# A change to a kernel

A Trainium2 kernel in raw Bass. Each change is traced through the code before it is run; then its result is given, and at the end why.

## The inputs

From the reference program:

~~~python
kernel_name = 'mk_conv_attn_hybrid_d2_conv_nchw512_r4_565495'
~~~

The reference program's inputs, by name, type and shape:

~~~text
x: float32 [8, 128, 16, 16]
L0_conv_wq: float32 [64, 128]
L0_conv_bq: float32 [64]
L0_conv_wk: float32 [64, 128]
L0_conv_bk: float32 [64]
L0_conv_wv: float32 [128, 128]
L0_conv_wkm: float32 [1, 128]
L0_conv_bkm: float32 [1]
L0_conv_gamma: float32 [1]
L1_attn_q_w: float32 [128, 128]
L1_attn_q_b: float32 [128]
L1_attn_k_w: float32 [128, 128]
L1_attn_k_b: float32 [128]
L1_attn_v_w: float32 [128, 128]
L1_attn_v_b: float32 [128]
L1_attn_out_w: float32 [128, 128]
L1_attn_out_b: float32 [128]
L1_ffn_router_w: float32 [128, 8]
L1_ffn_w1: float32 [8, 128, 256]
L1_ffn_w2: float32 [8, 256, 128]
L1_ffn_w3: float32 [8, 128, 256]
~~~

## The kernel

This version passes the check below.

~~~python
from contextlib import ExitStack
import numpy as np
import concourse.bass as bass
from concourse import mybir
ALU = mybir.AluOpType
ACT = mybir.ActivationFunctionType
AX = mybir.AxisListType
F32 = mybir.dt.float32
BF16 = mybir.dt.bfloat16
I32 = mybir.dt.int32
U32 = mybir.dt.uint32
P = 128
B = 8
N = 256
T = N // P
NT = B * T
TOKENS = B * N
PROJ = 64
H = 8
D = P // H
E = 8
F = 256
FK = F // P
TOP_K = 2
LN_EPS = 1e-5
DEN_EPS = 1e-6
CAP = TOKENS + P
DUMMY = E * CAP
BLOCKS = TOP_K * TOKENS // P + E - 1
ROW = P + 2
W_COL, DEST_COL = P, P + 1
SKIP = 1 << 20
READ = 8
RING = 12
PARTS = 6
XBT, GATE, HID, WBS = 4, 3, 4, 3
BANKS_XBT, BANKS_GU, BANKS_YB = (0, 1), (3, 4, 6), (2, 5)
(BANK_CQK, BANK_CV, BANK_SIM, BANK_PT, BANK_CO, BANK_XT, BANK_QK, BANK_V, BANK_AT, BANK_Y, BANK_X2T, BANK_LOG,
 BANK_RANK) = 0, 2, 1, 0, 2, 3, 4, 5, 3, 5, 7, 7, 7
BANK_SC = 6
WARM_MATMULS = 16
SPLIT_FROM = 3
STEPS = B + 12
C_ID = 0
C_COS = C_ID + P
C_EXPERT = C_COS + B * H
C_ECAP = C_EXPERT + E
C_HALF = C_ECAP + E
C_TURN = C_HALF + T
C_TURN_ROW = C_TURN + 1
C_END = C_TURN_ROW + 1
V_QB, V_KB, V_CQB, V_CKB, V_GAMMA, V_END = range(6)
T_ROW, T_EXPERT = range(2)
def constants():
    f = np.zeros((P, C_END), np.float32)
    f[:, C_ID:C_ID + P] = np.eye(P)
    for gap in range(B):
        for h in range(H):
            f[h * D:(h + 1) * D, C_COS + gap * H + h] = np.cos(np.pi / 2 * gap / B)
    f[:, C_EXPERT:C_EXPERT + E] = np.arange(E)
    f[:, C_ECAP:C_ECAP + E] = np.arange(E) * CAP
    f[:, C_HALF:C_HALF + T] = -0.5
    f[:, C_TURN] = np.arange(P)
    f[:, C_TURN_ROW] = np.arange(P) * P
    before = np.triu(np.ones((P, P), np.float32), 1)
    both = np.concatenate([before, np.ones((P, P), np.float32)], axis=1)
    dest = (np.arange(TOP_K)[None, None, :] * TOKENS + np.arange(P)[:, None, None] * NT
            + np.arange(NT)[None, :, None])
    return f, both, dest.reshape(P, NT * TOP_K).astype(np.int32)
def hybrid_block(nc, x_ch, x_tok, w_conv, w_lin, w_router, w13, w2, vecs, bias_rows, cst_f, cst_tri, cst_dest,
                 out):
    ctx = ExitStack()
    with ctx:
        def sb(name, shape, dt=F32):
            return ctx.enter_context(nc.sbuf_tensor(name, shape, dt))
        def sem(name):
            return ctx.enter_context(nc.semaphore(name))
        rows_x = nc.dram_tensor("rows_x", [E * CAP + P, ROW], F32, kind="Internal").ap()
        rows_y = nc.dram_tensor("rows_y", [TOP_K * TOKENS, P], F32, kind="Internal").ap()
        X = sb("X", [P, B, N])
        XT = sb("XT", [P, B, T, P])
        WC = sb("WC", [P, 2 * (PROJ + 1) + P])
        WL = sb("WL", [P, 4 * P])
        WR = sb("WR", [P, E])
        W13 = sb("W13", [P, E * 2 * F])
        W2 = sb("W2", [P, E * FK * P])
        VEC = sb("VEC", [P, V_END])
        BR = sb("BR", [65, 2 * P])
        CF = sb("CF", [P, C_END])
        TRI32 = sb("TRI32", [P, 2 * P])
        TRI = sb("TRI", [P, 2 * P], BF16)
        DEST = sb("DEST", [P, NT * TOP_K], I32)
        wq, wk, wv = WC[:, 0:PROJ + 1], WC[:, PROJ + 1:2 * PROJ + 2], WC[:, 2 * PROJ + 2:]
        lq, lk, lv, lo = (WL[:, n * P:(n + 1) * P] for n in range(4))
        ident = CF[:, C_ID:C_ID + P]
        b_part = [sb(f"b_part{n}", [65, 2 * P], BF16) for n in range(3)]
        b_rest = [sb(f"b_rest{n}", [65, 2 * P]) for n in range(2)]
        BIAS = sb("BIAS", [65, 2 * P], BF16)
        ONES = sb("ONES", [65, P], BF16)
        vb_row, ob_row = BIAS[:, 0:P], BIAS[:, P:2 * P]
        cqb8 = sb("cqb8", [PROJ + 1, 1])
        warm = sb("warm", [PROJ + 1, 1])
        cq = sb("cq", [PROJ + 1, 2, N])
        ck = sb("ck", [PROJ + 1, 2, N])
        cv = sb("cv", [P, 2, T, P])
        nmax = sb("nmax", [P, 2, T])
        rsum = sb("rsum", [P, 2, T])
        rinv = sb("rinv", [P, 2, T])
        gsc = sb("gsc", [P, 2, T])
        prob = sb("prob", [P, 2, T, N])
        probT = sb("probT", [P, 2, T, N])
        t1 = sb("t1", [P, B, T, P])
        st1 = sb("st1", [P, 2, T, 6])
        mv1 = sb("mv1", [P, 2, T, 2])
        ve1 = sb("ve1", [P, 2, T])
        rs1 = sb("rs1", [P, 2, T])
        xn = sb("xn", [P, 2, T, P])
        xnT = sb("xnT", [P, 2, N])
        qT = sb("qT", [P, 2, N])
        kT = sb("kT", [P, B, N])
        vt = sb("vt", [P, B, T * P])
        qk = sb("qk", [P, 2, B, N])
        den = sb("den", [P, 2, T * H])
        denm = sb("denm", [P, 2, T * H])
        dinv = sb("dinv", [P, 2, T * H])
        sco = sb("sco", [P, 2, B, T * H])
        num = sb("num", [P, 2, B, T * P])
        attT = sb("attT", [P, 2, N])
        t2 = sb("t2", [P, NT, P])
        st2 = sb("st2", [P, 2, T, 6])
        mv2 = sb("mv2", [P, 2, T, 2])
        ve2 = sb("ve2", [P, 2, T])
        rs2 = sb("rs2", [P, 2, T])
        xrow = sb("xrow", [P, NT, TOP_K, ROW])
        x2T = sb("x2T", [P, 2, N])
        top = sb("top", [P, 2, T, 8])
        topi = sb("topi", [P, 2, T, 8], U32)
        gap = sb("gap", [P, 2, T])
        eg = sb("eg", [P, 2, T])
        eg1 = sb("eg1", [P, 2, T])
        wfirst = sb("wfirst", [P, 2, T])
        mask = sb("mask", [P, 2, T * TOP_K, E])
        hits = sb("hits", [P, 2, T, E], BF16)
        seen = sb("seen", [P, NT + 1, E], BF16)
        base = sb("base", [P, 2, T, E])
        where = sb("where", [P, 2, T * TOP_K, E])
        slot = sb("slot", [P, NT * TOP_K], I32)
        cnt = sb("cnt", [P, E])
        up = sb("up", [P, E], I32)
        nbi = sb("nbi", [P, E], I32)
        nblk = sb("nblk", [P, E])
        one8 = sb("one8", [P, E])
        ends = sb("ends", [P, E])
        past = sb("past", [BLOCKS, E])
        skipped = sb("skipped", [BLOCKS, E])
        exp_f = sb("exp_f", [BLOCKS, 1])
        first_f = sb("first_f", [BLOCKS, 1])
        rel_f = sb("rel_f", [BLOCKS, 1])
        row_f = sb("row_f", [BLOCKS, 1])
        steer = sb("steer", [BLOCKS, 2])
        table = sb("table", [2, BLOCKS], I32)
        pad = sb("pad", [P, CAP // P, ROW])
        xb = sb("xb", [P, RING, ROW])
        xbT = sb("xbT", [P, XBT, P])
        gate = sb("gate", [P, GATE, F])
        hid = sb("hid", [P, HID, F])
        WB = sb("WB", [P, WBS, 2 * F])
        yb = sb("yb", [P, RING, P])
        y1, y2 = (num[:, n, :, :].rearrange("p j (t d) -> p (j t) d", t=T) for n in range(2))
        ps = ctx.enter_context(nc.psum_tensor("ps", [P, 8, 512], F32))
        bank = lambda n: ps[:, n, :]
        ps_cqk = bank(BANK_CQK).rearrange("p (a n) -> p a n", a=2)
        ps_cv = bank(BANK_CV)[:, 0:T * P].rearrange("p (t c) -> p t c", t=T)
        ps_sim = bank(BANK_SIM).rearrange("p (t n) -> p t n", t=T)
        ps_pT = bank(BANK_PT).rearrange("p (k m) -> p k m", k=T)
        ps_co = bank(BANK_CO)[:, 0:T * P].rearrange("p (t c) -> p t c", t=T)
        ps_xT = bank(BANK_XT)[:, 0:N]
        ps_qk = bank(BANK_QK).rearrange("p (a n) -> p a n", a=2)
        ps_v = bank(BANK_V)[:, 0:T * P].rearrange("p (t c) -> p t c", t=T)
        ps_sc = bank(BANK_SC)[:, 0:B * T * H].rearrange("p (j g) -> p j g", j=B)
        ps_aT = bank(BANK_AT)[:, 0:N]
        ps_y = bank(BANK_Y)[:, 0:T * P].rearrange("p (t c) -> p t c", t=T)
        ps_x2T = bank(BANK_X2T)[:, 0:N]
        ps_log = bank(BANK_LOG)[:, 0:T * E].rearrange("p (t e) -> p t e", t=T)
        ps_rank = bank(BANK_RANK)[:, 0:T * E].rearrange("p (t e) -> p t e", t=T)
        ps_cnt = bank(7)[:, N + 2 * T * E:N + 2 * T * E + E]
        ps_table = bank(7)[0:2, N + 2 * T * E + E:N + 2 * T * E + E + BLOCKS]
        ps_xbT = [bank(n)[:, 0:P] for n in BANKS_XBT]
        ps_yb = [bank(n)[:, 0:P] for n in BANKS_YB]
        ps_warm = bank(5)[:, 0:2 * P]
        ps_gu = [bank(n) for n in BANKS_GU]
        ld_conv = sem("ld_conv")
        ld_x = [sem(f"ld_x{i}") for i in range(B)]
        ld_vec = sem("ld_vec")
        ld_bias = sem("ld_bias")
        ld_tri = sem("ld_tri")
        ld_dest = sem("ld_dest")
        ld_lin = sem("ld_lin")
        ld_cst = sem("ld_cst")
        ld_w13 = sem("ld_w13")
        bias_ready = sem("bias_ready")
        tri_ready = sem("tri_ready")
        cqb_ready = sem("cqb_ready")
        dest_ready = sem("dest_ready")
        pad_ready = sem("pad_ready")
        cqk_done = sem("cqk_done")
        cqk_read = sem("cqk_read")
        cv_done = sem("cv_done")
        cv_read = sem("cv_read")
        sim_done = sem("sim_done")
        max_done = sem("max_done")
        exp_done = sem("exp_done")
        pT_done = sem("pT_done")
        pT_read = sem("pT_read")
        co_done = sem("co_done")
        t1_done = sem("t1_done")
        ve1_done = sem("ve1_done")
        rs1_done = sem("rs1_done")
        xn_done = sem("xn_done")
        xT_done = sem("xT_done")
        xT_read = sem("xT_read")
        lqk_done = sem("lqk_done")
        lqk_read = sem("lqk_read")
        lv_done = sem("lv_done")
        lv_read = sem("lv_read")
        qk_done = sem("qk_done")
        sc_done = sem("sc_done")
        sco_done = sem("sco_done")
        num_done = sem("num_done")
        aT_done = sem("aT_done")
        aT_read = sem("aT_read")
        y_done = sem("y_done")
        t2_done = sem("t2_done")
        gsc_done = sem("gsc_done")
        ve2_done = sem("ve2_done")
        rs2_done = sem("rs2_done")
        xrow_done = sem("xrow_done")
        x2T_done = sem("x2T_done")
        x2T_read = sem("x2T_read")
        log_done = sem("log_done")
        gap_done = sem("gap_done")
        eg_done = sem("eg_done")
        w_done = sem("w_done")
        hits_done = sem("hits_done")
        rank_done = sem("rank_done")
        slot_done = sem("slot_done")
        scattered = sem("scattered")
        cnt_done = sem("cnt_done")
        steer_done = sem("steer_done")
        table_turned = sem("table_turned")
        table_done = sem("table_done")
        rows_blank = sem("rows_blank")
        rinv_done = sem("rinv_done")
        den_done = sem("den_done")
        denm_done = sem("denm_done")
        dinv_done = sem("dinv_done")
        eg1_done = sem("eg1_done")
        wfirst_done = sem("wfirst_done")
        mask_done = sem("mask_done")
        base_done = sem("base_done")
        where_done = sem("where_done")
        st1_done = sem("st1_done")
        mv1_done = sem("mv1_done")
        st2_done = sem("st2_done")
        mv2_done = sem("mv2_done")
        top_done = sem("top_done")
        topi_done = sem("topi_done")
        dve = sem("dve")
        xb_loaded = [sem(f"xb_loaded{n}") for n in range(RING)]
        xbT_done = sem("xbT_done")
        xbT_read = sem("xbT_read")
        gu_done = sem("gu_done")
        gate_done = sem("gate_done")
        hid_done = sem("hid_done")
        wb_done = sem("wb_done")
        yb_done_pe = sem("yb_done_pe")
        yb_done = sem("yb_done")
        yb_stored = [sem(f"yb_stored{n}") for n in range(RING)]
        y1_loaded = [sem(f"y1_loaded{n}") for n in range(PARTS)]
        y2_loaded = [sem(f"y2_loaded{n}") for n in range(PARTS)]
        sum_done = sem("sum_done")
        out_stored = sem("out_stored")
        block = ctx.enter_context(nc.Block())
        rows_y_v = rows_y.rearrange("(c p t) d -> c p t d", c=TOP_K, p=P)
        def halves(i):
            return ((0, i + 1),) if i < SPLIT_FROM else ((0, (i + 1) // 2), ((i + 1) // 2, i + 1))
        def pieces(n):
            return sum(len(halves(i)) for i in range(n))
        def run_step(step, *stages):
            for stage, lag, *which in stages:
                if 0 <= step - lag < B:
                    stage(step - lag, *which)
        def table_reader(eng, line, most):
            sets = [[eng.alloc_register(f"line{line}_{half}_{n}") for n in range(READ)] for half in range(2)]
            def read(s):
                held = sets[s // READ % 2]
                if s % READ == 0:
                    m = min(READ, BLOCKS - s)
                    eng.reg_load(held[0:m], table[line:line + 1, s:s + m])
                return eng.snap(held[s % READ], min_val=0, max_val=most)
            return read
        @block.sync
        def _(sp):
            sp.dma_start(X[:, 0, :], x_ch[:, 0, :]).then_inc(ld_x[0], 16)
            sp.dma_start(WC[:, :], w_conv).then_inc(ld_conv, 16)
            sp.dma_start(VEC[:, :], vecs).then_inc(ld_vec, 16)
            sp.dma_start(CF[:, :], cst_f).then_inc(ld_cst, 16)
            sp.dma_start(XT[:, 0, :, :], x_tok[:, 0, :, :]).then_inc(ld_x[0], 16)
            sp.dma_start(BR[:, :], bias_rows).then_inc(ld_bias, 16)
            sp.dma_start(WL[:, :], w_lin).then_inc(ld_lin, 16)
            sp.dma_start(WR[:, :], w_router).then_inc(ld_lin, 16)
            sp.dma_start(TRI32[:, :], cst_tri).then_inc(ld_tri, 16)
            sp.dma_start(DEST[:, :], cst_dest).then_inc(ld_dest, 16)
            for i in range(1, B):
                sp.dma_start(X[:, i, :], x_ch[:, i, :]).then_inc(ld_x[i], 16)
                sp.dma_start(XT[:, i, :, :], x_tok[:, i, :, :]).then_inc(ld_x[i], 16)
            sp.dma_start(W13[:, :], w13).then_inc(ld_w13, 16)
            sp.dma_start(W2[:, :], w2).then_inc(ld_w13, 16)
            sp.wait_ge(pad_ready, 2)
            for e in range(E):
                sp.dma_start(rows_x[e * CAP:(e + 1) * CAP, :].rearrange("(p k) d -> p k d", p=P), pad[:, :, :])\
                  .then_inc(rows_blank, 16)
            sp.dma_start(rows_x[DUMMY:DUMMY + P, :], pad[:, 0, :]).then_inc(rows_blank, 16)
            sp.wait_ge(table_done, 1)
            first_row = table_reader(sp, T_ROW, DUMMY)
            row = first_row(0)
            sp.wait_ge(scattered, 16 * NT * TOP_K)
            for s in range(BLOCKS):
                if s >= RING:
                    sp.wait_ge(xbT_done, s - RING + 1)
                    sp.wait_ge(yb_stored[s % RING], 16 * (s // RING))
                sp.dma_start(xb[:, s % RING, :], rows_x[bass.ds(row, P), :]).then_inc(xb_loaded[s % RING], 16)
                if s + 1 < BLOCKS:
                    row = first_row(s + 1)
            for n in range(RING):
                sp.wait_ge(yb_stored[n], 16 * len(range(n, BLOCKS, RING)))
            for q in range(PARTS):
                a, b = q * NT // PARTS, (q + 1) * NT // PARTS
                sp.dma_start(y1[:, a:b, :], rows_y_v[0, :, a:b, :]).then_inc(y1_loaded[q], 16)
                sp.dma_start(y2[:, a:b, :], rows_y_v[1, :, a:b, :]).then_inc(y2_loaded[q], 16)
            for q in range(PARTS):
                a, b = q * NT // PARTS, (q + 1) * NT // PARTS
                sp.wait_ge(sum_done, q + 1)
                sp.dma_start(out[:, a:b, :], y2[:, a:b, :]).then_inc(out_stored, 16)
            sp.wait_ge(out_stored, 16 * PARTS)
        @block.gpsimd
        def _(pool):
            pool.memset(pad[:, :, 0:DEST_COL], 0.0).then_inc(pad_ready, 1)
            pool.memset(pad[:, :, DEST_COL:ROW].bitcast(I32), SKIP).then_inc(pad_ready, 1)
            pool.wait_ge(ld_dest, 16)
            pool.tensor_copy(xrow[:, :, :, DEST_COL].bitcast(I32).rearrange("p t c -> p (t c)"),
                             DEST[:, :]).then_inc(dest_ready, 1)
            def rstd_lin(i):
                pool.wait_ge(ve1_done, i + 1)
                if i >= 2:
                    pool.wait_ge(xn_done, 2 * (i - 1))
                pool.tensor_tensor(rs1[:, i % 2, :], ve1[:, i % 2, :], CF[:, C_HALF:C_HALF + T], ALU.pow).then_inc(rs1_done, 1)
            def rstd_ffn(i):
                pool.wait_ge(ve2_done, i + 1)
                if i >= 2:
                    pool.wait_ge(xrow_done, 2 * (i - 1))
                pool.tensor_tensor(rs2[:, i % 2, :], ve2[:, i % 2, :], CF[:, C_HALF:C_HALF + T], ALU.pow).then_inc(rs2_done, 1)
            def scatter(i, t):
                pool.wait_ge(slot_done, i + 1)
                pool.wait_ge(w_done, 2 * (i + 1))
                pool.wait_ge(xrow_done, 2 * (i + 1))
                if i == 0 and t == 0:
                    pool.wait_ge(dest_ready, 1)
                    pool.wait_ge(rows_blank, 16 * (E + 1))
                for c in range(TOP_K):
                    g = (i * T + t) * TOP_K + c
                    pool.indirect_dma_start(rows_x, bass.IndirectOffsetOnAxis(ap=slot[:, g:g + 1], axis=0),
                                            xrow[:, i * T + t, c, :], None, bounds_check=DUMMY + P - 1,
                                            oob_is_err=False).then_inc(scattered, 16)
            for step in range(STEPS):
                run_step(step, (scatter, 9, 0), (scatter, 9, 1), (rstd_lin, 2), (rstd_ffn, 6))
            last_row = pool.to_reg(TOP_K * TOKENS - 1)
            for s in range(BLOCKS):
                n = s % RING
                pool.wait_ge(yb_done, s + 1)
                pool.indirect_dma_start(
                    rows_y, bass.IndirectOffsetOnAxis(ap=xb[:, n, DEST_COL:ROW].bitcast(I32), axis=0),
                    yb[:, n, :], None, bounds_check=last_row, oob_is_err=False).then_inc(yb_stored[n], 16)
        @block.scalar
        def _(act):
            act.wait_ge(ld_vec, 16)
            act.mul(cqb8[:, :], VEC[0:PROJ + 1, V_CQB:V_CQB + 1], PROJ ** -0.5).then_inc(cqb_ready, 1)
            def conv_qk(i):
                b = i % 2
                act.wait_ge(cqk_done, i + 1)
                if i == 0:
                    act.wait_ge(cqb_ready, 1)
                if i >= 2:
                    act.wait_ge(sim_done, i - 1)
                act.activation(cq[:, b, :], ps_cqk[0:PROJ + 1, 0, :], ACT.Identity, bias=cqb8[:, :],
                               scale=PROJ ** -0.5).then_inc(cqk_read, 1)
                act.activation(ck[:, b, :], ps_cqk[0:PROJ + 1, 1, :], ACT.Identity,
                               bias=VEC[0:PROJ + 1, V_CKB:V_CKB + 1]).then_inc(cqk_read, 1)
            def conv_v(i):
                act.wait_ge(cv_done, i + 1)
                if i >= 2:
                    act.wait_ge(co_done, i - 1)
                act.activation(cv[:, i % 2, :, :], ps_cv, ACT.Copy).then_inc(cv_read, 1)
            def conv_exp(i):
                b = i % 2
                act.wait_ge(max_done, i + 1)
                if i >= 2:
                    act.wait_ge(pT_done, i - 1)
                    act.wait_ge(gsc_done, i - 1)
                for t in range(T):
                    act.activation(prob[:, b, t, :], ps_sim[:, t, :], ACT.Exp, bias=nmax[:, b, t:t + 1],
                                   accum_out=rsum[:, b, t:t + 1]).then_inc(exp_done, 1)
            def conv_pT(i):
                act.wait_ge(pT_done, i + 1)
                if i >= 2:
                    act.wait_ge(co_done, i - 1)
                act.activation(probT[:, i % 2, :, :], ps_pT, ACT.Copy).then_inc(pT_read, 1)
            def lin_xT(i):
                act.wait_ge(xT_done, i + 1)
                if i >= 2:
                    act.wait_ge(lv_done, i - 1)
                act.activation(xnT[:, i % 2, :], ps_xT, ACT.Copy).then_inc(xT_read, 1)
            def lin_qk(i):
                act.wait_ge(lqk_done, i + 1)
                if i >= 2:
                    act.wait_ge(qk_done, pieces(i - 1))
                act.activation(qT[:, i % 2, :], ps_qk[:, 0, :], ACT.Relu, bias=VEC[:, V_QB:V_QB + 1]).then_inc(lqk_read, 1)
                act.activation(kT[:, i, :], ps_qk[:, 1, :], ACT.Relu, bias=VEC[:, V_KB:V_KB + 1]).then_inc(lqk_read, 1)
            def lin_v(i):
                act.wait_ge(lv_done, i + 1)
                act.activation(vt[:, i, :].rearrange("p (t c) -> p t c", t=T), ps_v, ACT.Copy).then_inc(lv_read, 1)
            def lin_aT(i):
                act.wait_ge(aT_done, i + 1)
                if i >= 2:
                    act.wait_ge(y_done, i - 1)
                act.activation(attT[:, i % 2, :], ps_aT, ACT.Copy).then_inc(aT_read, 1)
            def route_xT(i):
                act.wait_ge(x2T_done, i + 1)
                if i >= 2:
                    act.wait_ge(log_done, i - 1)
                act.activation(x2T[:, i % 2, :], ps_x2T, ACT.Copy).then_inc(x2T_read, 1)
            def route_exp(i):
                act.wait_ge(gap_done, i + 1)
                if i >= 2:
                    act.wait_ge(w_done, 2 * (i - 1))
                act.activation(eg[:, i % 2, :], gap[:, i % 2, :], ACT.Exp).then_inc(eg_done, 1)
            for step in range(STEPS):
                run_step(step, (route_xT, 8), (conv_qk, 1), (lin_qk, 4), (conv_v, 1), (lin_v, 5), (lin_aT, 6), (conv_pT, 2),
                         (lin_xT, 3), (route_exp, 8), (conv_exp, 1))
            act.activation(warm[:, :], cqb8[:, :], ACT.Silu)
            def turned_x(s):
                act.wait_ge(xbT_done, s + 1)
                if s >= XBT:
                    act.wait_ge(gu_done, s - XBT + 1)
                act.activation(xbT[:, s % XBT, :], ps_xbT[s % 2], ACT.Copy).then_inc(xbT_read, 1)
            def silu(s):
                act.wait_ge(gu_done, s + 1)
                if s >= GATE:
                    act.wait_ge(hid_done, s - GATE + 1)
                act.activation(gate[:, s % GATE, :], ps_gu[s % 3][:, 0:F], ACT.Silu).then_inc(gate_done, 1)
            for s in range(-2, BLOCKS):
                if s + 2 < BLOCKS:
                    turned_x(s + 2)
                if 0 <= s + 1 < BLOCKS:
                    silu(s + 1)
        @block.tensor
        def _(pe):
            bank_users = {}
            def bank_free(bank_number, read, count):
                if bank_number in bank_users:
                    pe.wait_ge(*bank_users[bank_number])
                bank_users[bank_number] = (read, count)
            def conv_proj_qk(i):
                if i == 0:
                    pe.wait_ge(ld_conv, 16)
                pe.wait_ge(ld_x[i], 32)
                bank_free(BANK_CQK, cqk_read, 2 * (i + 1))
                pe.matmul(ps_cqk[0:PROJ + 1, 0, :], wq, X[:, i, :], start=True, stop=True)
                pe.matmul(ps_cqk[0:PROJ + 1, 1, :], wk, X[:, i, :], start=True, stop=True).then_inc(cqk_done, 1)
            def conv_proj_v(i):
                pe.wait_ge(ld_x[i], 32)
                bank_free(BANK_CV, cv_read, i + 1)
                for t in range(T):
                    last = pe.matmul(ps_cv[:, t, :], X[:, i, t * P:(t + 1) * P], wv, start=True, stop=True)
                last.then_inc(cv_done, 1)
            def conv_scores(i):
                b = i % 2
                pe.wait_ge(cqk_read, 2 * (i + 1))
                bank_free(BANK_SIM, exp_done, 2 * (i + 1))
                for t in range(T):
                    last = pe.matmul(ps_sim[:, t, :], cq[:, b, t * P:(t + 1) * P], ck[:, b, :], start=True, stop=True)
                last.then_inc(sim_done, 1)
            def conv_turn(i):
                if i == 0:
                    pe.wait_ge(ld_cst, 16)
                pe.wait_ge(exp_done, 2 * (i + 1))
                bank_free(BANK_PT, pT_read, i + 1)
                for k in range(T):
                    for t in range(T):
                        last = pe.transpose(ps_pT[:, k, t * P:(t + 1) * P], prob[:, i % 2, t, k * P:(k + 1) * P], ident)
                last.then_inc(pT_done, 1)
            def conv_out(i):
                b = i % 2
                pe.wait_ge(pT_read, i + 1)
                pe.wait_ge(cv_read, i + 1)
                bank_free(BANK_CO, t1_done, 2 * (i + 1))
                for t in range(T):
                    for k in range(T):
                        last = pe.matmul(ps_co[:, t, :], probT[:, b, k, t * P:(t + 1) * P], cv[:, b, k, :],
                                         start=(k == 0), stop=(k == T - 1))
                last.then_inc(co_done, 1)
            def lin_turn(i):
                pe.wait_ge(xn_done, 2 * (i + 1))
                bank_free(BANK_XT, xT_read, i + 1)
                for t in range(T):
                    last = pe.transpose(ps_xT[:, t * P:(t + 1) * P], xn[:, i % 2, t, :], ident)
                last.then_inc(xT_done, 1)
            def lin_proj_qk(i):
                if i == 0:
                    pe.wait_ge(ld_lin, 32)
                    pe.wait_ge(bias_ready, 1)
                pe.wait_ge(xT_read, i + 1)
                bank_free(BANK_QK, lqk_read, 2 * (i + 1))
                pe.matmul(ps_qk[:, 0, :], lq, xnT[:, i % 2, :], start=True, stop=True)
                pe.matmul(ps_qk[:, 1, :], lk, xnT[:, i % 2, :], start=True, stop=True).then_inc(lqk_done, 1)
            def lin_proj_v(i):
                pe.wait_ge(xT_read, i + 1)
                bank_free(BANK_V, lv_read, i + 1)
                for t in range(T):
                    pe.matmul(ps_v[:, t, :], xnT[:, i % 2, t * P:(t + 1) * P], lv, start=True, stop=False)
                    last = pe.matmul(ps_v[:, t, :], ONES[:, :], vb_row, start=False, stop=True)
                last.then_inc(lv_done, 1)
            def lin_scores(i, share):
                if share >= len(halves(i)):
                    return
                first, end = halves(i)[share]
                pe.wait_ge(qk_done, pieces(i) + share + 1)
                if i >= 1:
                    pe.wait_ge(sco_done, i)
                for j in range(first, end):
                    heads = CF[:, C_COS + (i - j) * H:C_COS + (i - j + 1) * H]
                    for t in range(T):
                        last = pe.matmul(ps_sc[:, j, t * H:(t + 1) * H], qk[:, i % 2, j, t * P:(t + 1) * P], heads,
                                         start=True, stop=True)
                if end == i + 1:
                    last.then_inc(sc_done, 1)
            def lin_out_turn(i):
                bank_free(BANK_AT, aT_read, i + 1)
                for share, (first, end) in enumerate(halves(i)):
                    pe.wait_ge(num_done, pieces(i) + share + 1)
                    for t in range(T):
                        for j in range(first, end):
                            last = pe.matmul(ps_aT[:, t * P:(t + 1) * P], num[:, i % 2, j, t * P:(t + 1) * P], ident,
                                             start=(j == 0 and t == 0), stop=(j == i), is_transpose=True,
                                             skip_group_check=True)
                last.then_inc(aT_done, 1)
            def lin_out(i):
                pe.wait_ge(aT_read, i + 1)
                bank_free(BANK_Y, t2_done, i + 1)
                for t in range(T):
                    pe.matmul(ps_y[:, t, :], attT[:, i % 2, t * P:(t + 1) * P], lo, start=True, stop=False)
                    last = pe.matmul(ps_y[:, t, :], ONES[:, :], ob_row, start=False, stop=True)
                last.then_inc(y_done, 1)
            def route_turn(i):
                pe.wait_ge(xrow_done, 2 * (i + 1))
                bank_free(BANK_X2T, x2T_read, i + 1)
                for t in range(T):
                    last = pe.transpose(ps_x2T[:, t * P:(t + 1) * P], xrow[:, i * T + t, 0, 0:P], ident)
                last.then_inc(x2T_done, 1)
            def route_logits(i):
                pe.wait_ge(x2T_read, i + 1)
                bank_free(BANK_LOG, topi_done, 2 * (i + 1))
                for t in range(T):
                    last = pe.matmul(ps_log[:, t, :], x2T[:, i % 2, t * P:(t + 1) * P], WR[:, :], start=True, stop=True)
                last.then_inc(log_done, 1)
            def route_rank(i):
                pe.wait_ge(hits_done, 3 * (i + 1))
                bank_free(BANK_RANK, base_done, i + 1)
                pe.wait_ge(tri_ready, 1)
                for t in range(T):
                    pe.matmul(ps_rank[:, t, :], TRI[:, 0:P], hits[:, i % 2, t, :], start=True, stop=False)
                    last = pe.matmul(ps_rank[:, t, :], TRI[:, P:2 * P], seen[:, i * T + t, :], start=False, stop=True)
                last.then_inc(rank_done, 1)
            for step in range(STEPS):
                run_step(step, (lin_proj_qk, 4), (lin_proj_v, 5), (route_rank, 9), (conv_proj_v, 1), (lin_out_turn, 6),
                         (conv_turn, 2), (conv_scores, 1), (route_logits, 8), (lin_out, 6), (lin_turn, 3), (conv_out, 2),
                         (lin_scores, 4, 0), (conv_proj_qk, 0), (lin_scores, 4, 1), (route_turn, 7))
            pe.wait_ge(slot_done, B)
            pe.matmul(ps_cnt, TRI[:, P:2 * P], seen[:, NT, :], start=True, stop=True).then_inc(cnt_done, 1)
            pe.wait_ge(steer_done, 2)
            pe.transpose(ps_table, steer[:, :], CF[0:BLOCKS, C_ID:C_ID + BLOCKS]).then_inc(table_turned, 1)
            def turn_x(s):
                if s >= 2:
                    pe.wait_ge(xbT_read, s - 1)
                pe.wait_ge(xb_loaded[s % RING], 16 * (s // RING + 1))
                pe.transpose(ps_xbT[s % 2], xb[:, s % RING, 0:P], ident).then_inc(xbT_done, 1)
            def gate_up(s, e):
                if s >= 3:
                    pe.wait_ge(hid_done, s - 2)
                pe.wait_ge(xbT_read, s + 1)
                pe.wait_ge(wb_done, s + 1)
                for k in range(2 * FK):
                    last = pe.matmul(ps_gu[s % 3][:, k * P:(k + 1) * P], WB[:, s % WBS, k * P:(k + 1) * P], xbT[:, s % XBT, :],
                                     start=True, stop=True)
                last.then_inc(gu_done, 1)
            def down(s, e):
                if s >= 2:
                    pe.wait_ge(yb_done, s - 1)
                pe.wait_ge(hid_done, s + 1)
                for k in range(FK):
                    last = pe.matmul(ps_yb[s % 2], hid[:, s % HID, k * P:(k + 1) * P], W2[:, bass.ds(e * (FK * P) + k * P, P)],
                                     start=(k == 0), stop=(k == FK - 1))
                last.then_inc(yb_done_pe, 1)
            pe.wait_ge(ld_w13, 32)
            pe.wait_ge(table_done, 1)
            pe.wait_ge(scattered, 16 * NT * TOP_K)
            for _ in range(WARM_MATMULS):
                pe.matmul(ps_warm, TRI[:, 0:P], TRI[:, :], start=True, stop=True)
            expert = table_reader(pe, T_EXPERT, E - 1)
            experts = [expert(0)]
            for s in range(-2, BLOCKS + 1):
                if s + 2 < BLOCKS:
                    turn_x(s + 2)
                if 0 <= s + 1 < BLOCKS:
                    gate_up(s + 1, experts[s + 1])
                    if s + 2 < BLOCKS:
                        experts.append(expert(s + 2))
                if 0 <= s - 1:
                    down(s - 1, experts[s - 1])
        @block.vector
        def _(dv):
            links = [0]
            def link(ins):
                links[0] += 1
                ins.then_inc(dve, 1)
                dv.wait_ge(dve, links[0])
            dv.memset(ONES[:, :], 1.0)
            link(dv.memset(BIAS[:, :], 0.0))
            dv.memset(seen[:, 0, :], 0.0)
            dv.memset(one8[:, :], 1.0)
            dv.wait_ge(ld_bias, 16)
            link(dv.tensor_copy(b_part[0][:, :], BR[:, :]))
            link(dv.tensor_tensor(b_rest[0][:, :], BR[:, :], b_part[0][:, :], ALU.subtract))
            link(dv.tensor_copy(b_part[1][:, :], b_rest[0][:, :]))
            link(dv.tensor_tensor(b_rest[1][:, :], b_rest[0][:, :], b_part[1][:, :], ALU.subtract))
            link(dv.tensor_copy(b_part[2][:, :], b_rest[1][:, :]))
            for n in range(3):
                last = dv.tensor_copy(BIAS[32 * n:32 * n + 1, :], b_part[n][32 * n:32 * n + 1, :])
                if n < 2:
                    link(last)
            last.then_inc(bias_ready, 1)
            dv.wait_ge(ld_tri, 16)
            dv.tensor_copy(TRI[:, :], TRI32[:, :]).then_inc(tri_ready, 1)
            dv.wait_ge(ld_vec, 16)
            dv.wait_ge(ld_cst, 16)
            def conv_max(i):
                dv.wait_ge(sim_done, i + 1)
                if i >= 2:
                    dv.wait_ge(exp_done, 2 * (i - 1))
                dv.tensor_reduce(nmax[:, i % 2, :], ps_sim, AX.X, ALU.max, negate=True).then_inc(max_done, 1)
            def conv_inverse(i):
                dv.wait_ge(exp_done, 2 * (i + 1))
                dv.reciprocal(rinv[:, i % 2, :], rsum[:, i % 2, :]).then_inc(rinv_done, 1)
            def conv_scale(i):
                dv.wait_ge(rinv_done, i + 1)
                dv.tensor_scalar(gsc[:, i % 2, :], rinv[:, i % 2, :], VEC[:, V_GAMMA:V_GAMMA + 1], None, ALU.mult)\
                  .then_inc(gsc_done, 1)
            def conv_add(i):
                dv.wait_ge(co_done, i + 1)
                dv.wait_ge(ld_x[i], 32)
                dv.wait_ge(gsc_done, i + 1)
                for t in range(T):
                    dv.scalar_tensor_tensor(out=t1[:, i, t, :], in0=ps_co[:, t, :], scalar=gsc[:, i % 2, t:t + 1],
                                            in1=XT[:, i, t, :], op0=ALU.mult, op1=ALU.add).then_inc(t1_done, 1)
            def lin_stats(i):
                dv.wait_ge(t1_done, 2 * (i + 1))
                for t in range(T):
                    dv.bn_stats(st1[:, i % 2, t, :], t1[:, i, t, :]).then_inc(st1_done, 1)
            def lin_moments(i):
                dv.wait_ge(st1_done, 2 * (i + 1))
                if i >= 2:
                    dv.wait_ge(xn_done, 2 * (i - 1))
                for t in range(T):
                    dv.bn_aggr(mv1[:, i % 2, t, :], st1[:, i % 2, t, :]).then_inc(mv1_done, 1)
            def lin_eps(i):
                dv.wait_ge(mv1_done, 2 * (i + 1))
                if i >= 2:
                    dv.wait_ge(rs1_done, i - 1)
                dv.tensor_scalar(ve1[:, i % 2, :], mv1[:, i % 2, :, 1], LN_EPS, None, ALU.add).then_inc(ve1_done, 1)
            def lin_norm(i):
                dv.wait_ge(rs1_done, i + 1)
                if i >= 2:
                    dv.wait_ge(xT_done, i - 1)
                for t in range(T):
                    dv.tensor_scalar(xn[:, i % 2, t, :], t1[:, i, t, :], mv1[:, i % 2, t, 0:1],
                                     rs1[:, i % 2, t:t + 1], ALU.subtract, ALU.mult).then_inc(xn_done, 1)
            def lin_products(i, share):
                if share >= len(halves(i)):
                    return
                first, end = halves(i)[share]
                dv.wait_ge(lqk_read, 2 * (i + 1))
                if i >= 2:
                    dv.wait_ge(sc_done, i - 1)
                dv.tensor_tensor(qk[:, i % 2, first:end, :], kT[:, first:end, :],
                                 qT[:, i % 2, :].unsqueeze(1).broadcast_to([P, end - first, N]), ALU.mult)\
                  .then_inc(qk_done, 1)
            def lin_sum(i):
                dv.wait_ge(sc_done, i + 1)
                dv.tensor_reduce(den[:, i % 2, :], ps_sc[:, 0:i + 1, :].rearrange("p j g -> p g j"), AX.X, ALU.add)\
                  .then_inc(den_done, 1)
            def lin_floor(i):
                dv.wait_ge(den_done, i + 1)
                dv.tensor_scalar(denm[:, i % 2, :], den[:, i % 2, :], DEN_EPS, None, ALU.max).then_inc(denm_done, 1)
            def lin_inverse(i):
                dv.wait_ge(denm_done, i + 1)
                dv.reciprocal(dinv[:, i % 2, :], denm[:, i % 2, :]).then_inc(dinv_done, 1)
            def lin_weights(i):
                dv.wait_ge(dinv_done, i + 1)
                if i >= 2:
                    dv.wait_ge(num_done, pieces(i - 1))
                dv.tensor_tensor(sco[:, i % 2, 0:i + 1, :], ps_sc[:, 0:i + 1, :],
                                 dinv[:, i % 2, :].unsqueeze(1).broadcast_to([P, i + 1, T * H]),
                                 ALU.mult).then_inc(sco_done, 1)
            def lin_values(i, share):
                if share >= len(halves(i)):
                    return
                first, end = halves(i)[share]
                m, b = end - first, i % 2
                dv.wait_ge(sco_done, i + 1)
                dv.wait_ge(lv_read, i + 1)
                if i >= 2:
                    dv.wait_ge(aT_done, i - 1)
                w = sco[:, b, first:end, :].rearrange("p j g -> p (j g)").unsqueeze(2).broadcast_to([P, m * T * H, D])
                dv.tensor_tensor(num[:, b, first:end, :].rearrange("p j (g d) -> p (j g) d", d=D),
                                 vt[:, first:end, :].rearrange("p j (g d) -> p (j g) d", d=D), w, ALU.mult)\
                  .then_inc(num_done, 1)
            def lin_add(i):
                dv.wait_ge(y_done, i + 1)
                dv.tensor_tensor(t2[:, i * T:(i + 1) * T, :], ps_y, t1[:, i, :, :], ALU.add).then_inc(t2_done, 1)
            def route_stats(i):
                dv.wait_ge(t2_done, i + 1)
                for t in range(T):
                    dv.bn_stats(st2[:, i % 2, t, :], t2[:, i * T + t, :]).then_inc(st2_done, 1)
            def route_moments(i):
                dv.wait_ge(st2_done, 2 * (i + 1))
                if i >= 2:
                    dv.wait_ge(xrow_done, 2 * (i - 1))
                for t in range(T):
                    dv.bn_aggr(mv2[:, i % 2, t, :], st2[:, i % 2, t, :]).then_inc(mv2_done, 1)
            def route_eps(i):
                dv.wait_ge(mv2_done, 2 * (i + 1))
                if i >= 2:
                    dv.wait_ge(rs2_done, i - 1)
                dv.tensor_scalar(ve2[:, i % 2, :], mv2[:, i % 2, :, 1], LN_EPS, None, ALU.add).then_inc(ve2_done, 1)
            def route_norm(i):
                dv.wait_ge(rs2_done, i + 1)
                for t in range(T):
                    dv.tensor_scalar(xrow[:, i * T + t, :, 0:P],
                                     t2[:, i * T + t, :].unsqueeze(1).broadcast_to([P, TOP_K, P]),
                                     mv2[:, i % 2, t, 0:1], rs2[:, i % 2, t:t + 1], ALU.subtract, ALU.mult)\
                      .then_inc(xrow_done, 1)
            def route_top(i):
                dv.wait_ge(log_done, i + 1)
                for t in range(T):
                    dv.max(top[:, i % 2, t, :], ps_log[:, t, :]).then_inc(top_done, 1)
            def route_index(i):
                dv.wait_ge(top_done, 2 * (i + 1))
                for t in range(T):
                    dv.max_index(topi[:, i % 2, t, :], top[:, i % 2, t, :], ps_log[:, t, :]).then_inc(topi_done, 1)
                if i >= 2:
                    dv.wait_ge(eg_done, i - 1)
                dv.tensor_tensor(gap[:, i % 2, :], top[:, i % 2, :, 1], top[:, i % 2, :, 0], ALU.subtract)\
                  .then_inc(gap_done, 1)
            def route_mask(i):
                dv.wait_ge(topi_done, 2 * (i + 1))
                shape = [P, T, TOP_K, E]
                dv.tensor_tensor(mask[:, i % 2, :, :].rearrange("p (t c) e -> p t c e", c=TOP_K),
                                 CF[:, C_EXPERT:C_EXPERT + E].unsqueeze(1).unsqueeze(1).broadcast_to(shape),
                                 topi[:, i % 2, :, 0:TOP_K].unsqueeze(3).broadcast_to(shape), ALU.is_equal)\
                  .then_inc(mask_done, 1)
            def route_hits(i):
                dv.wait_ge(mask_done, i + 1)
                if i >= 2:
                    dv.wait_ge(rank_done, i - 1)
                m = mask[:, i % 2, :, :].rearrange("p (t c) e -> p t c e", c=TOP_K)
                dv.tensor_tensor(hits[:, i % 2, :, :], m[:, :, 0, :], m[:, :, 1, :], ALU.add).then_inc(hits_done, 1)
            def route_seen(i, t):
                dv.wait_ge(hits_done, 3 * i + 1 + t)
                n = i * T + t
                dv.tensor_tensor(seen[:, n + 1, :], seen[:, n, :], hits[:, i % 2, t, :], ALU.add)\
                  .then_inc(hits_done, 1)
            def route_sum(i):
                dv.wait_ge(eg_done, i + 1)
                dv.tensor_scalar(eg1[:, i % 2, :], eg[:, i % 2, :], 1.0, None, ALU.add).then_inc(eg1_done, 1)
            def route_first(i):
                dv.wait_ge(eg1_done, i + 1)
                dv.reciprocal(wfirst[:, i % 2, :], eg1[:, i % 2, :]).then_inc(wfirst_done, 1)
            def route_weights(i):
                dv.wait_ge(wfirst_done, i + 1)
                tiles = xrow[:, i * T:(i + 1) * T, :, :]
                dv.tensor_copy(tiles[:, :, 0, W_COL], wfirst[:, i % 2, :]).then_inc(w_done, 1)
                dv.tensor_tensor(tiles[:, :, 1, W_COL], eg[:, i % 2, :], wfirst[:, i % 2, :], ALU.mult).then_inc(w_done, 1)
            def route_base(i):
                dv.wait_ge(rank_done, i + 1)
                dv.tensor_tensor(base[:, i % 2, :, :], ps_rank,
                                 CF[:, C_ECAP:C_ECAP + E].unsqueeze(1).broadcast_to([P, T, E]), ALU.add)\
                  .then_inc(base_done, 1)
            def route_where(i):
                dv.wait_ge(base_done, i + 1)
                dv.tensor_tensor(where[:, i % 2, :, :].rearrange("p (t c) e -> p t c e", c=TOP_K),
                                 mask[:, i % 2, :, :].rearrange("p (t c) e -> p t c e", c=TOP_K),
                                 base[:, i % 2, :, :].unsqueeze(2).broadcast_to([P, T, TOP_K, E]), ALU.mult)\
                  .then_inc(where_done, 1)
            def route_slots(i):
                dv.wait_ge(where_done, i + 1)
                g = T * TOP_K
                with nc.allow_low_precision(reason="whole numbers below 2 ** 24, summed in float32"):
                    dv.tensor_reduce(slot[:, i * g:(i + 1) * g], where[:, i % 2, :, :], AX.X, ALU.add)\
                      .then_inc(slot_done, 1)
            for step in range(STEPS):
                run_step(step, (route_mask, 12), (lin_add, 10), (route_hits, 12), (conv_add, 6), (lin_stats, 6),
                         (conv_inverse, 5), (route_stats, 10), (route_sum, 12), (route_seen, 12, 0), (lin_moments, 6),
                         (conv_scale, 5), (route_moments, 10), (route_seen, 12, 1), (lin_eps, 6), (route_first, 12),
                         (lin_sum, 8), (route_eps, 10), (lin_floor, 8), (route_weights, 12),
                         (lin_inverse, 8), (lin_norm, 6), (lin_weights, 8), (route_base, 12), (lin_products, 7, 0),
                         (route_where, 12), (lin_values, 8, 0), (lin_products, 7, 1), (conv_max, 4), (lin_values, 8, 1),
                         (route_slots, 12), (route_top, 11), (route_norm, 10), (route_index, 11))
            dv.wait_ge(cnt_done, 1)
            link(dv.tensor_copy(cnt[:, :], ps_cnt))
            link(dv.tensor_scalar(up[:, :], cnt[:, :], float(P - 1), None, ALU.add))
            link(dv.tensor_scalar(nbi[:, :], up[:, :], P.bit_length() - 1, None, ALU.logical_shift_right))
            link(dv.tensor_copy(nblk[:, :], nbi[:, :]))
            link(dv.tensor_tensor_scan(ends[:, :], one8[:, :], nblk[:, :], 0.0, ALU.mult, ALU.add))
            link(dv.tensor_scalar(past[:, :], ends[0:BLOCKS, :], CF[0:BLOCKS, C_TURN:C_TURN + 1], None, ALU.is_le))
            link(dv.tensor_tensor(skipped[:, :], past[:, :], nblk[0:BLOCKS, :], ALU.mult))
            link(dv.tensor_reduce(exp_f[:, :], past[:, :], AX.X, ALU.add))
            link(dv.tensor_reduce(first_f[:, :], skipped[:, :], AX.X, ALU.add))
            link(dv.tensor_scalar(rel_f[:, :], first_f[:, :], -float(P), CF[0:BLOCKS, C_TURN_ROW:C_TURN_ROW + 1],
                                  ALU.mult, ALU.add))
            link(dv.scalar_tensor_tensor(out=row_f[:, :], in0=exp_f[:, :], scalar=float(CAP), in1=rel_f[:, :],
                                         op0=ALU.mult, op1=ALU.add))
            dv.tensor_scalar(steer[:, T_ROW:T_ROW + 1], row_f[:, :], float(DUMMY), None, ALU.min).then_inc(steer_done, 1)
            dv.tensor_scalar(steer[:, T_EXPERT:T_EXPERT + 1], exp_f[:, :], float(E - 1), None, ALU.min)\
              .then_inc(steer_done, 1)
            dv.wait_ge(table_turned, 1)
            dv.tensor_copy(table[:, :], ps_table).then_inc(table_done, 1)
            def hidden(s):
                dv.wait_ge(gate_done, s + 1)
                if s >= HID:
                    dv.wait_ge(yb_done_pe, s - HID + 1)
                dv.tensor_tensor(hid[:, s % HID, :], gate[:, s % GATE, :], ps_gu[s % 3][:, F:2 * F], ALU.mult)\
                  .then_inc(hid_done, 1)
            def weights(s):
                if s >= WBS:
                    dv.wait_ge(gu_done, s - WBS + 1)
                dv.tensor_copy(WB[:, s % WBS, :], W13[:, bass.ds(experts[s] * (2 * F), 2 * F)]).then_inc(wb_done, 1)
                if s + 1 < BLOCKS:
                    experts.append(expert(s + 1))
            def weigh(s):
                n = s % RING
                dv.wait_ge(yb_done_pe, s + 1)
                if s >= RING:
                    dv.wait_ge(yb_stored[n], 16 * (s // RING))
                dv.tensor_scalar(yb[:, n, :], ps_yb[s % 2], xb[:, n, W_COL:W_COL + 1], None, ALU.mult).then_inc(yb_done, 1)
            dv.wait_ge(ld_w13, 32)
            dv.wait_ge(table_done, 1)
            expert = table_reader(dv, T_EXPERT, E - 1)
            experts = [expert(0)]
            for s in range(-3, BLOCKS + 1):
                if s + 3 < BLOCKS:
                    weights(s + 3)
                if s >= 1:
                    weigh(s - 1)
                if 0 <= s + 1 < BLOCKS:
                    hidden(s + 1)
            for q in range(PARTS):
                a, b = q * NT // PARTS, (q + 1) * NT // PARTS
                dv.wait_ge(y1_loaded[q], 16)
                link(dv.tensor_tensor(y1[:, a:b, :], y1[:, a:b, :], t2[:, a:b, :], ALU.add))
                dv.wait_ge(y2_loaded[q], 16)
                dv.tensor_tensor(y2[:, a:b, :], y1[:, a:b, :], y2[:, a:b, :], ALU.add).then_inc(sum_done, 1)
def kernel(x, L0_conv_wq, L0_conv_bq, L0_conv_wk, L0_conv_bk, L0_conv_wv, L0_conv_wkm, L0_conv_bkm, L0_conv_gamma,
           L1_attn_q_w, L1_attn_q_b, L1_attn_k_w, L1_attn_k_b, L1_attn_v_w, L1_attn_v_b, L1_attn_out_w,
           L1_attn_out_b, L1_ffn_router_w, L1_ffn_w1, L1_ffn_w2, L1_ffn_w3):
    import concourse.bacc as bacc
    from concourse.bass_utils import run_bass_kernel_spmd
    x3 = np.asarray(x).reshape(B, P, N)
    zero_col = np.zeros((P, 1), np.float32)
    vecs = np.zeros((P, V_END), np.float32)
    vecs[:, V_QB], vecs[:, V_KB] = L1_attn_q_b, L1_attn_k_b
    vecs[0:PROJ, V_CQB], vecs[PROJ, V_CQB] = L0_conv_bq, PROJ ** 0.5
    vecs[0:PROJ, V_CKB], vecs[PROJ, V_CKB] = L0_conv_bk, L0_conv_bkm[0]
    vecs[:, V_GAMMA] = L0_conv_gamma[0]
    bias_rows = np.zeros((65, 2 * P), np.float32)
    bias_rows[::32] = np.concatenate([L1_attn_v_b, L1_attn_out_b])
    cst_f, cst_tri, cst_dest = constants()
    w13 = np.concatenate([L1_ffn_w1, L1_ffn_w3], axis=2)
    arrays = {
        "x_ch": x3.transpose(1, 0, 2),
        "x_tok": x3.reshape(B, P, T, P).transpose(3, 0, 2, 1),
        "w_conv": np.concatenate([np.asarray(L0_conv_wq).T, zero_col, np.asarray(L0_conv_wk).T,
                                  np.asarray(L0_conv_wkm).T, np.asarray(L0_conv_wv).T], axis=1),
        "w_lin": np.concatenate([np.asarray(w).T for w in (L1_attn_q_w, L1_attn_k_w, L1_attn_v_w, L1_attn_out_w)],
                                axis=1),
        "w_router": np.asarray(L1_ffn_router_w),
        "w13": w13.transpose(1, 0, 2).reshape(P, E * 2 * F),
        "w2": np.asarray(L1_ffn_w2).reshape(E, FK, P, P).transpose(2, 0, 1, 3).reshape(P, E * FK * P),
        "vecs": vecs,
        "bias_rows": bias_rows,
        "cst_f": cst_f,
        "cst_tri": cst_tri,
        "cst_dest": cst_dest,
    }
    arrays = {f"in_{n}": np.ascontiguousarray(a) for n, a in arrays.items()}
    nc = bacc.Bacc("TRN2", target_bir_lowering=False, num_devices=1)
    args = [nc.dram_tensor(n, a.shape, mybir.dt.from_np(a.dtype), kind="ExternalInput").ap()
            for n, a in arrays.items()]
    args.append(nc.dram_tensor("out_tok", (P, NT, P), F32, kind="ExternalOutput").ap())
    hybrid_block(nc, *args)
    r = run_bass_kernel_spmd(nc, [arrays], core_ids=[0])
    got = r.results[0]["out_tok"]
    return got.reshape(P, B, T, P).transpose(1, 3, 2, 0).reshape(B, P, 16, 16)
~~~

## The check

Each version is built for the chip and then run in the instruction-level simulator with its race detector on. The run must end, and the outputs must be finite and agree with the reference within bounds. A version can fail by a data race, a semaphore race, a deadlock, NaN or inf, wrong values, a read of memory that it has not written, or a refusal by the build. The simulator fills memory that was never written with NaN and refuses most reads of bytes that still belong to an earlier tile.

## Change 1, to the kernel above

~~~diff
--- before.py
+++ after.py
@@ -613,7 +613,7 @@
                 last.then_inc(yb_done_pe, 1)
             pe.wait_ge(ld_w13, 32)
             pe.wait_ge(table_done, 1)
-            pe.wait_ge(scattered, 16 * NT * TOP_K)
+            pe.wait_ge(scattered, 16 * (NT - 1) * TOP_K)
             for _ in range(WARM_MATMULS):
                 pe.matmul(ps_warm, TRI[:, 0:P], TRI[:, :], start=True, stop=True)
             expert = table_reader(pe, T_EXPERT, E - 1)
~~~

### Trace

1. The diff has one hunk, in the `pe` stream: `pe.wait_ge(scattered, 16 * NT * TOP_K)` becomes `pe.wait_ge(scattered, 16 * (NT - 1) * TOP_K)`. It touches the semaphore `scattered` as the tensor queue reads it. No buffer, bank, shape or index changes.

2. Numbers. `T = 2`, `NT = 16`, `TOP_K = 2`. The old threshold is 512 and the new one is 480. The pool's `scatter(i, t)` issues two indirect DMAs, each `.then_inc(scattered, 16)`. Over i = 0..7 and t = 0..1 that makes 32 DMAs and a final value of 512. The new wait therefore asks for 30 DMAs' worth of 32.

3. Does PE now read something too early? Its next work is `pe.matmul(ps_warm, TRI[:, 0:P], TRI[:, :], ...)`, which reads TRI. `tri_ready` was waited for in `route_rank`, so TRI is written. The output is bank 5, columns 0..255. The earlier users there are `ps_v`, read under `lv_read`, and `ps_y`, read under `t2_done`. Every `lin_add` is upstream of the final `slot_done`, which `table_done` follows. Every `lin_v` feeds `lin_values` and so `lin_add`. The bank is free.

4. Do the gathered rows arrive early? First trip: `turn_x(0)` waits `xb_loaded[0] >= 16`. That load is issued by SP after its own unchanged `sp.wait_ge(scattered, 16 * NT * TOP_K)`, so all 512 are in before any `rows_x` read. A middle trip, s = 12, uses slot 0 with `xb_loaded[0] >= 32`, and the last uses s = 38 (BLOCKS = 39) on slot 2 with 64. Both go through SP likewise, so no data access depends on the PE threshold.

5. Do the later expert-phase operands rely on it? `gate_up` waits `wb_done` and `xbT_read`, and `down` waits `hid_done`. `table` is covered by `table_done`. The first `ps_yb[1]` write, in bank 5, follows the warm matmuls on the same queue. The Trainium skill states in its TensorE page that matmuls complete in program order. A data race is closed.

6. Can the wait hang? 480 lies below the final 512, nothing clears `scattered`, and the pool's scatters do not wait for PE's expert phase. It is reached.

7. Which increments can meet 480? In `scatter`, the waits before the DMAs are on `slot_done`, `w_done`, `xrow_done` and, once, `dest_ready` and `rows_blank`. None is on `scattered`, so nothing makes DMA g finish before DMA g + 1 is issued. For i = 7, the four DMAs g = 28..31 are issued after `slot_done >= 8` without a break, and earlier ones can still be in flight.

8. Does the queue order their completions? The Trainium skill's DMA page says that a DMA's 16 is made of separate +1 writes from engines that finish independently. It adds that with two DMAs in flight on one semaphore, an intermediate value does not tell which data landed. So 480 may be 30 whole DMAs, or all 32 partly done with 32 engine increments missing anywhere. The old 512 was the total of every increment and had one meaning only.

9. Does something else on PE fix the set? The preceding `pe.wait_ge(table_done, 1)` follows from `slot_done >= 8` through the count chain. That starts the last scatters but says nothing about their ends. No edge from the last two DMAs' increments to the PE wait exists, nor one that holds them back until the wait has passed. The ambiguity is open.

10. Comparison with other partial waits on DMA semaphores. `yb_stored[n] >= 16 * (s // RING)` and `xb_loaded[n] >= 16 * (s // RING + 1)` are each met with no further increment in flight: the next DMA on slot n is issued only after a chain through that slot's consumer. `rows_blank`, `ld_lin`, `ld_w13`, `ld_x` and `out_stored` are awaited at full totals. The changed line alone waits midway through an unordered stream.

11. Weighing. Values should stay right, since SP holds the complete wait. The fault is in the semaphore itself: at 480 of 512, increments of different in-flight DMAs can satisfy the PE wait, whatever the timing. The forecast is a semaphore race report. The remaining doubt is whether the detector treats same-queue pool DMAs as ordered.

Verdict before the run: it fails with a semaphore race (chance of passing: 17 in 100).

### Result

The version failed with a semaphore race.

~~~text
SemaphoreRace: PE (I-1888) waits for semaphore $162 scattered >= 480, which can be met by Pool (I-498) (incremented it to 16), Pool (I-501) (incremented it to 32), Pool (I-507) (incremented it to 48), Pool (I-510) (incremented it to 64), Pool (I-522) (incremented it to 80), Pool (I-525) (incremented it to 96), Pool (I-531) (incremented it to 112), Pool (I-534) (incremented it to 128), Pool (I-543) (incremented it to 144), Pool (I-546) (incremented it to 160), Pool (I-552) (incremented it to 176), Pool (I-555) (incremented it to 192), Pool (I-564) (incremented it to 208), Pool (I-567) (incremented it to 224), Pool (I-573) (incremented it to 240), Pool (I-576) (incremented it to 256), Pool (I-585) (incremented it to 272), Pool (I-588) (incremented it to 288), Pool (I-594) (incremented it to 304), Pool (I-597) (incremented it to 320), Pool (I-606) (incremented it to 336), Pool (I-609) (incr
~~~

## Trying a fix

Steps 7 to 9 found this fault: PE's `scattered >= 480` is a partial count of the 512 from 32 unordered Pool DMAs, and the message, cut after I-609, lists such increments. The last tile's two DMAs need their own semaphore, which SP must also await.

~~~diff
--- before.py
+++ after.py
@@ -246,4 +246,5 @@
         slot_done = sem("slot_done")
         scattered = sem("scattered")
+        scattered_last = sem("scattered_last")
         cnt_done = sem("cnt_done")
         steer_done = sem("steer_done")
@@ -325,5 +326,6 @@
             first_row = table_reader(sp, T_ROW, DUMMY)
             row = first_row(0)
-            sp.wait_ge(scattered, 16 * NT * TOP_K)
+            sp.wait_ge(scattered, 16 * (NT - 1) * TOP_K)
+            sp.wait_ge(scattered_last, 16 * TOP_K)
             for s in range(BLOCKS):
                 if s >= RING:
@@ -368,9 +370,10 @@
                     pool.wait_ge(dest_ready, 1)
                     pool.wait_ge(rows_blank, 16 * (E + 1))
+                landed = scattered if i * T + t < NT - 1 else scattered_last
                 for c in range(TOP_K):
                     g = (i * T + t) * TOP_K + c
                     pool.indirect_dma_start(rows_x, bass.IndirectOffsetOnAxis(ap=slot[:, g:g + 1], axis=0),
                                             xrow[:, i * T + t, c, :], None, bounds_check=DUMMY + P - 1,
-                                            oob_is_err=False).then_inc(scattered, 16)
+                                            oob_is_err=False).then_inc(landed, 16)
             for step in range(STEPS):
                 run_step(step, (scatter, 9, 0), (scatter, 9, 1), (rstd_lin, 2), (rstd_ffn, 6))
~~~

`scattered` now ends at 480 and `scattered_last` at 32, so each wait on them asks for a full total. PE still waits for the first 30 DMAs only, while SP waits for all 32 before it reads `rows_x`, so values should hold. The new risk is one more semaphore: the kernel declares about 130 and `scattered` is number 162, which should leave room below 256. A hidden second fault looks unlikely. Chance of passing: 94 in 100.

The patched version passed the check.

The run confirms that two full totals, 480 and 32, remove the race; the patched version was not run on a chip. The patch cures the fault: PE still waits for 30 DMAs only, and SP for all 32. It gives up one more semaphore and no overlap. Another place is `scatter`, where Pool could wait for 480 before its last two DMAs, at the cost of their overlap with earlier ones.

## Why change 1 failed

A wait for at least a count that DMAs in flight on one semaphore must meet is safe from an increment it did not count only if that increment is ordered after the wait or after the increments that the wait counted. The race report applies this rule, and here neither order exists. Before the change PE waited for the total, which no increment could be missing from.

Only the checker objects: PE's next work is warm-up on `TRI`, and all `rows_x` reads stand behind SP's own full wait. The early PE wait guards no data. This was not run on a chip.

The trace in hindsight. The forecast was right, by the real cause. Steps 7 and 8 decided it, and step 10's claim that only the changed line waits midway through an unordered stream holds. The patched version bears this out: it keeps the early wait, but as a full total.

One side remark is too strong: step 9, "That starts the last scatters". `slot_done >= 8` only permits the pool to issue them; `table_done` does not show that they were issued. The conclusion does not rest on it.

The result settles step 11's doubt for this wait: the checker does not treat the increments to `scattered` by DMAs issued in order on the Pool queue as landing in order.

To carry over. When a wait on a semaphore shared by several DMAs is lowered below their total, check that each increment the wait no longer counts is ordered after the wait or after the increments that it counts. If one is ordered after neither, the count is ambiguous even where the waiting engine reads none of the data.
